# First-layer edge pass: softmax weights handed to VectorE through PSUM, and the destination one-hot built per slot from the SBUF iota

A Trainium2 kernel in raw Bass, reviewed for correctness before it was run.

## The reference

~~~python
import numpy as np
import jax
import jax.numpy as jnp
def _softmax(x, axis=-1):
    return jax.nn.softmax(x, axis=axis)
def _gelu(x):
    return jax.nn.gelu(x, approximate=True)
def _silu(x):
    return jax.nn.silu(x)
def _sigmoid(x):
    return jax.nn.sigmoid(x)
def _layernorm(x, axis=-1, eps=1e-05):
    m = jnp.mean(x, axis=axis, keepdims=True)
    v = jnp.var(x, axis=axis, keepdims=True)
    return (x - m) / jnp.sqrt(v + eps)
def _scatter_add(tgt, idx, src, axis=0):
    return tgt.at[idx].add(src)
def _segment_sum(src, seg, n):
    return jax.ops.segment_sum(src, seg, n)
kernel_name = 'mk_gnn_resnorm_d2_gnn_r8_0d7f06'
def setup_inputs(seed: int=0):
    np.random.seed(seed)
    _w = jnp.asarray
    def _rec_inputs():
        import jax
        import jax.numpy as jnp
        _gk = jax.random.key(seed)
        x = -0.000202 + 1 * jax.random.normal(jax.random.fold_in(_gk, 1), (12500, 128), jnp.float32)
        _s = jax.random.randint(jax.random.fold_in(_gk, 2), (100000,), 0, 12500, jnp.int32)
        _d = jax.random.randint(jax.random.fold_in(_gk, 3), (100000,), 0, 12500, jnp.int32)
        _loop = jnp.arange(12500, dtype=jnp.int32)
        src = jnp.concatenate([_s, _d, _loop])
        dst = jnp.concatenate([_d, _s, _loop])
        _o = jnp.argsort(dst, stable=True)
        src = src[_o]
        dst = dst[_o]
        edge_attr_128 = -4.21973e-05 + 0.999841 * jax.random.normal(jax.random.fold_in(_gk, 11), (212500, 128), jnp.float32)
        return (x, src, dst, edge_attr_128)
    x, src, dst, edge_attr_128 = _rec_inputs()
    def _L0_gnn_setup():
        import jax, jax.numpy as jnp
        import numpy as np
        NUM_HEADS = 8
        BN_EPS = 1e-05
        ATTN_EPS = 1e-06
        key = jax.random.key(seed)
        N, E, D = (6250, 75000, 128)
        ks = jax.random.split(key, 7)
        s = 1.0 / np.sqrt(D).astype(np.float32)
        return {'x': jax.random.normal(ks[0], (N, D), jnp.float32), 'edge_attr': jax.random.normal(ks[1], (E, D), jnp.float32), 'WQ': jax.random.normal(ks[2], (D, D), jnp.float32) * s, 'WK': jax.random.normal(ks[3], (D, D), jnp.float32) * s, 'WV': jax.random.normal(ks[4], (D, D), jnp.float32) * s, 'WE': jax.random.normal(ks[5], (D, D), jnp.float32) * s, 'bn_gamma': jnp.ones((D,), jnp.float32), 'bn_beta': jnp.zeros((D,), jnp.float32), 'edge_index': jax.random.randint(ks[6], (2, E), 0, N, dtype=jnp.int32)}
    _L0_gnn_all = _L0_gnn_setup()
    _L0_gnn_in = {k: v for k, v in _L0_gnn_all.items() if k in ('WQ', 'WK', 'WV', 'WE', 'bn_gamma', 'bn_beta')}
    del _L0_gnn_all
    def _L1_gnn_setup():
        import jax, jax.numpy as jnp
        import numpy as np
        NEG_SLOPE = 0.2
        BN_EPS = 1e-05
        SM_EPS = 1e-16
        def _bn_relu(h, gamma, beta):
            mu = h.mean(axis=0)
            var = ((h - mu) ** 2).mean(axis=0)
            return jax.nn.relu((h - mu) * jax.lax.rsqrt(var + BN_EPS) * gamma + beta)
        N, E, C = (6250, 100000, 128)
        key = jax.random.key(seed)
        ks = jax.random.split(key, 12)
        s = 1.0 / np.sqrt(C)
        return {'x': jax.random.normal(ks[0], (N, C), jnp.float32), 'edge_index': jax.random.randint(ks[1], (2, E), 0, N, jnp.int64), 'W': jax.random.uniform(ks[2], (C, C), jnp.float32, -s, s), 'att_src': jax.random.uniform(ks[3], (C,), jnp.float32, -s, s), 'att_dst': jax.random.uniform(ks[4], (C,), jnp.float32, -s, s), 'bias_gat': jnp.zeros((C,), jnp.float32), 'W1': jax.random.uniform(ks[5], (C, C), jnp.float32, -s, s), 'b1': jax.random.uniform(ks[6], (C,), jnp.float32, -s, s), 'g1': jnp.ones((C,), jnp.float32), 'be1': jnp.zeros((C,), jnp.float32), 'W2': jax.random.uniform(ks[7], (C, C), jnp.float32, -s, s), 'b2': jax.random.uniform(ks[8], (C,), jnp.float32, -s, s), 'g2': jnp.ones((C,), jnp.float32), 'be2': jnp.zeros((C,), jnp.float32)}
    _L1_gnn_all = _L1_gnn_setup()
    _L1_gnn_in = {k: v for k, v in _L1_gnn_all.items() if k in ('W', 'att_src', 'att_dst', 'bias_gat', 'W1', 'b1', 'g1', 'be1', 'W2', 'b2', 'g2', 'be2')}
    del _L1_gnn_all
    return {'x': x, 'src': src, 'dst': dst, 'edge_attr_128': edge_attr_128, 'L0_gnn_WQ': _L0_gnn_in['WQ'], 'L0_gnn_WK': _L0_gnn_in['WK'], 'L0_gnn_WV': _L0_gnn_in['WV'], 'L0_gnn_WE': _L0_gnn_in['WE'], 'L0_gnn_bn_gamma': _L0_gnn_in['bn_gamma'], 'L0_gnn_bn_beta': _L0_gnn_in['bn_beta'], 'L1_gnn_W': _L1_gnn_in['W'], 'L1_gnn_att_src': _L1_gnn_in['att_src'], 'L1_gnn_att_dst': _L1_gnn_in['att_dst'], 'L1_gnn_bias_gat': _L1_gnn_in['bias_gat'], 'L1_gnn_W1': _L1_gnn_in['W1'], 'L1_gnn_b1': _L1_gnn_in['b1'], 'L1_gnn_g1': _L1_gnn_in['g1'], 'L1_gnn_be1': _L1_gnn_in['be1'], 'L1_gnn_W2': _L1_gnn_in['W2'], 'L1_gnn_b2': _L1_gnn_in['b2'], 'L1_gnn_g2': _L1_gnn_in['g2'], 'L1_gnn_be2': _L1_gnn_in['be2']}
def reference(x, src, dst, edge_attr_128, L0_gnn_WQ, L0_gnn_WK, L0_gnn_WV, L0_gnn_WE, L0_gnn_bn_gamma, L0_gnn_bn_beta, L1_gnn_W, L1_gnn_att_src, L1_gnn_att_dst, L1_gnn_bias_gat, L1_gnn_W1, L1_gnn_b1, L1_gnn_g1, L1_gnn_be1, L1_gnn_W2, L1_gnn_b2, L1_gnn_g2, L1_gnn_be2):
    import jax
    import jax.numpy as jnp
    def _L0_gnn_ref(x, edge_attr, WQ, WK, WV, WE, bn_gamma, bn_beta, edge_index):
        import jax, jax.numpy as jnp
        import numpy as np
        NUM_HEADS = 8
        BN_EPS = 1e-05
        ATTN_EPS = 1e-06
        N, D = x.shape
        H = NUM_HEADS
        dh = D // H
        Q = (x @ WQ).reshape(N, H, dh)
        K = (x @ WK).reshape(N, H, dh)
        V = (x @ WV).reshape(N, H, dh)
        Eh = (edge_attr @ WE).reshape(-1, H, dh)
        src, dst = (edge_index[0], edge_index[1])
        score = K[src] * Q[dst] / jnp.sqrt(jnp.float32(dh)) * Eh
        score = jnp.exp(jnp.clip(score.sum(-1, keepdims=True), -5.0, 5.0))
        msg = V[src] * score
        wV = jax.ops.segment_sum(msg, dst, num_segments=N)
        Z = jax.ops.segment_sum(score, dst, num_segments=N)
        h_attn = (wV / (Z + ATTN_EPS)).reshape(N, D)
        h = x + h_attn
        mean = h.mean(axis=0)
        var = jnp.mean((h - mean) ** 2, axis=0)
        return (h - mean) * jax.lax.rsqrt(var + BN_EPS) * bn_gamma + bn_beta
    def _L1_gnn_ref(x, edge_index, W, att_src, att_dst, bias_gat, W1, b1, g1, be1, W2, b2, g2, be2):
        import jax, jax.numpy as jnp
        import numpy as np
        NEG_SLOPE = 0.2
        BN_EPS = 1e-05
        SM_EPS = 1e-16
        def _bn_relu(h, gamma, beta):
            mu = h.mean(axis=0)
            var = ((h - mu) ** 2).mean(axis=0)
            return jax.nn.relu((h - mu) * jax.lax.rsqrt(var + BN_EPS) * gamma + beta)
        N = x.shape[0]
        loops = jnp.arange(N, dtype=edge_index.dtype)
        src = jnp.concatenate([edge_index[0], loops])
        dst = jnp.concatenate([edge_index[1], loops])
        xl = x @ W
        a_src = xl @ att_src
        a_dst = xl @ att_dst
        e = jax.nn.leaky_relu(a_src[src] + a_dst[dst], NEG_SLOPE)
        m = jax.ops.segment_max(e, dst, num_segments=N)
        e = jnp.exp(e - m[dst])
        denom = jax.ops.segment_sum(e, dst, num_segments=N)
        alpha = e / (denom[dst] + SM_EPS)
        out = jax.ops.segment_sum(alpha[:, None] * xl[src], dst, num_segments=N) + bias_gat
        h = _bn_relu(out @ W1 + b1, g1, be1)
        h = _bn_relu(h @ W2 + b2, g2, be2)
        return h + x
    edge_index = jnp.stack([src, dst])
    x = _layernorm(x + _L0_gnn_ref(x, edge_attr_128, L0_gnn_WQ, L0_gnn_WK, L0_gnn_WV, L0_gnn_WE, L0_gnn_bn_gamma, L0_gnn_bn_beta, edge_index), axis=-1)
    x = _layernorm(x + _L1_gnn_ref(x, edge_index, L1_gnn_W, L1_gnn_att_src, L1_gnn_att_dst, L1_gnn_bias_gat, L1_gnn_W1, L1_gnn_b1, L1_gnn_g1, L1_gnn_be1, L1_gnn_W2, L1_gnn_b2, L1_gnn_g2, L1_gnn_be2), axis=-1)
    return x
_drawn_inputs = setup_inputs
def setup_inputs(seed=0):
    import zlib
    import numpy as np
    out = dict(_drawn_inputs(seed))
    spreads = {'L0_gnn_bn_gamma': (1.0, 0.2),
     'L0_gnn_bn_beta': (0.0, 0.1),
     'L1_gnn_bias_gat': (0.0, 0.8),
     'L1_gnn_g1': (1.0, 0.2),
     'L1_gnn_be1': (0.0, 0.279),
     'L1_gnn_g2': (1.0, 0.2),
     'L1_gnn_be2': (0.0, 0.1)}
    factors = {'L1_gnn_b1': 8.0, 'L1_gnn_b2': 8.0}
    for name, (base, spread) in spreads.items():
        noise = np.random.default_rng([zlib.crc32(name.encode()), seed]).standard_normal(out[name].shape)
        drawn = base * np.exp(spread * noise) if base else spread * noise
        out[name] = jnp.asarray(drawn.astype(out[name].dtype))
    for name, factor in factors.items():
        out[name] = (out[name] * factor).astype(out[name].dtype)
    return out
~~~

## The kernel before

This version passed the check below.

Parts that the change does not touch are left out, as marked.

~~~python
from contextlib import ExitStack
import concourse.bass as bass
from concourse import mybir
F32 = mybir.dt.float32
I32 = mybir.dt.int32
ALU = mybir.AluOpType
ACT = mybir.ActivationFunctionType
AX = mybir.AxisListType.X
P = 128
D = 128
H = 8
DH = D // H
N = 12500
E = 212500
G = 512
NG = -(-N // G)
NP = NG * G
T = G // P
NB = NP // P
CE = 512
K = CE // P
U, V = 8, 16
B = 8
STAGES = 3
NC = -(-(-(-E // CE)) // V) * V
CR = 104
CJ = NC // CR
W = 64
SG = N // NG
ROW1 = 132
LAST = E - (NC - 1) * CE
FAR_ROW = 32
SHIFTS = N // W + 1
FAR = 1.0e6
MASKED = -1.0e30
NORM_EPS = 1e-5
PIECES = ((0, 3), (3, 12), (12, NG))
DEN_PIECES = ((0, 2), (2, 9), (9, 17), (17, NG))
XK_PIECES = ((0, 2), (2, 6), (6, 11), (11, 18), (18, NG))
LEAD = 2
DMA_LEAD = 16
ATTN_EPS = 1e-6
SM_EPS = 1e-16
ROW0 = 2 * D + H
SLOPE = 0.2
CLIP = 5.0
# ... lines 47 to 61 left out
def counted(nc, ctx, m, name):
    m["used"].append(ctx.enter_context(nc.semaphore(name)))
    return m["used"][-1]
def over_groups(eng, body):
# ... lines 66 to 68 left out
    body(NG - 1, 0)
def over_groups_ahead(eng, body, slots=2):
    with eng.Fori(0, (NG - 5) // slots) as turn:
        for s in range(slots):
# ... lines 73 to 75 left out
def exists(g):
    return not isinstance(g, int) or g < NG
def over_chunks(eng, body, last, slots):
    turns = last // slots - 1
    with eng.Fori(0, turns) as turn:
# ... lines 81 to 110 left out
def row(ap, i):
    entry = ap[bass.ds(i, 1)]
    return entry.rearrange("a p k d -> p (a k) d") if len(ap.shape) == 4 else entry.rearrange("a p k -> p (a k)")
def before(i, slot, each, slots):
    return (i - slot) * (each // slots)
def landed(i, slot, each, slots):
    return before(i, slot, each, slots) + each
def build(nc, xt, xk, src_cols, dst_rows, dst_cols, edges, weights, vectors, out):
    with ExitStack() as ctx:
        def sb(name, shape, dt=F32):
            return ctx.enter_context(nc.sbuf_tensor(name, shape, dt))
        def dram(name, shape, dt=F32):
            return nc.dram_tensor(name, shape, dt, kind="Internal").ap()
# ... lines 124 to 141 left out
        m["ident"] = sb("ident", [P, P])
        m["iota"] = sb("iota", [P, W])
        m["shifts"] = sb("shifts", [P, SHIFTS])
        m["used"] = []
        m["passed"] = ctx.enter_context(nc.semaphore("passed"))
        m["rows_in"] = [ctx.enter_context(nc.semaphore(f"rows_in{i}")) for i in range(V)]
# ... lines 148 to 162 left out
def edges0(nc, m, xk, src_cols, dst_rows, dst_cols, edges, weights, vectors):
    with ExitStack() as ctx:
        sem = lambda name: counted(nc, ctx, m, name)
        sb = lambda name, shape, dt=F32: ctx.enter_context(nc.sbuf_tensor(name, shape, dt))
        ps = lambda name, shape: ctx.enter_context(nc.psum_tensor(name, shape, F32))
# ... lines 168 to 174 left out
        q_stored = [sem(f"q_stored{s}") for s in range(2)]
        rows = acc[0:CR, 0, 0:CJ * CE].rearrange("p (j e) -> p j e", e=CE)
        low = acc[0:CR, 0, CJ * CE:2 * CJ * CE].rearrange("p (j e) -> p j e", e=CE)
        rows_i = acc[0:CR, 0, 2 * CJ * CE:3 * CJ * CE].bitcast(I32).rearrange("p (j e) -> p j e", e=CE)
        cols_i = acc[:, 0, 3 * CJ * CE:3 * CJ * CE + NC * K].bitcast(I32).rearrange("p (c k) -> p c k", k=K)
        nodes_x = acc[:, 1, :].rearrange("p (g k q) -> p g k q", k=T, q=P)
        base_f = sb("base_f", [P, CJ])
        base_i = sb("base_i", [P, CJ], I32)
        far_f = sb("far_f", [P, CJ])
        far_i = sb("far_i", [P, CJ], I32)
        base_all_i = sb("base_all_i", [P, NC], I32)
        base_all = sb("base_all", [P, NC])
        far_row = sb("far_row", [P, NC + 1])
        kv_out = sb("kv_out", [P, STAGES, T, 2 * D])
        q_out = sb("q_out", [P, 2, T, D])
        kv_rows = m["kv_table"].rearrange("(g p k) d -> g p (k d)", k=T, p=P)
        q_rows = m["q_table"].rearrange("(g p k) d -> g p (k d)", k=T, p=P)
        src_in = [sem(f"src_in{i}") for i in range(2)]
        edge_in = [sem(f"edge_in{u}") for u in range(4)]
        window_in = [sem(f"window_in{u}") for u in range(4)]
        kv_in = m["rows_in"][0:U]
        local_in = [sem(f"local_in{u}") for u in range(4)]
        local_ready, local_stored, line_made = sem("local_ready"), sem("local_stored"), sem("line_made")
        hot_ready, hott_ready = sem("hot_ready"), sem("hott_ready")
        sums_out, turned = sem("sums_out"), sem("spread_and_turned")
        gated, scored = sem("gated"), sem("scored")
        weighed, valued, summed, added = sem("weighed"), sem("valued"), sem("summed"), sem("added")
        mult, clear = sem("mult"), sem("cleared")
        idx = sb("idx", [P, 2, B * K], I32)
        eat = sb("eat", [P, 4, CE])
        qw = sb("qw", [W, 4, D])
        local = sb("local", [W, 4, CE])
        line = sb("line", [P, 1])
        kv = sb("kv_g", [P, U, K, ROW0])
        hot = sb("hot", [P, 4, K, W])
        hott = sb("hott", [W, 2, CE])
        prod = sb("prod", [P, CE])
        score = sb("score", [P, 2, K * H])
        sums = sb("sums", [W, 2, D + H])
        ps_pair = ps("ps_pair", [P, 2, 2, CE])
        ps_eh = ps_pair[:, 0].rearrange("p b (k d) -> p b k d", d=D)
        ps_q = ps_pair[:, 1].rearrange("p b (k d) -> p b k d", d=D)
        ps_sum = ps("ps_sum", [P, 2, CE // 2])
        ps_turn = ps("ps_turn", [P, 2, CE])
        ps_iota = ps("ps_iota", [P, CE])[:, 0:W]
        regs = ctx.enter_context(ExitStack())
        block = ctx.enter_context(nc.Block())
        @block.sync
        def _(sp):
            sp.dma_start(rows_i, dst_rows.rearrange("(p j) e -> p j e", j=CJ)).then_inc(rows_in, 16)
            sp.dma_start(cols_i, dst_cols).then_inc(cols_in, 16)
            def load_src(first, i):
                sp.dma_start(idx[:, i], src_cols[:, bass.ds(first, B * K)]).then_inc(src_in[i], 16)
            def load_edges(c, u):
                sp.dma_start(eat[:, u % 4], edges[bass.ds(c, 1)].rearrange("a d e -> d (a e)")).then_inc(edge_in[u % 4], 16)
            bases = base_registers(sp, regs, V, "sp0_base")
            def load_window(u, j):
                base = known_base(nc, sp, bases[j])
                sp.dma_start(qw[:, u % 4], m["q_table"][bass.ds(base, W), :]).then_inc(window_in[u % 4], 16)
            def load_local(c, u):
                sp.dma_start(local[:, u % 4], m["local_table"][bass.ds(c, 1), :].partition_broadcast(W)).then_inc(local_in[u % 4], 16)
            load_src(0, 0)
            load_src(B * K, 1)
            sp.wait_ge(base_ready, 1)
            sp.dma_start(m["base_table"].rearrange("(p j) -> p j", j=CJ), base_i[0:CR, :]).then_inc(base_stored, 16)
            sp.dma_start(m["far_table"].rearrange("(p j) -> p j", j=CJ), far_i[0:CR, :]).then_inc(base_stored, 16)
            def store_kv(g):
                sp.wait_ge(taken, 2 * g + 2)
                sp.dma_start(kv_rows[g], kv_out[:, g % STAGES].rearrange("p k d -> p (k d)")).then_inc(kv_stored[g % STAGES], 16)
            sp.wait_ge(local_ready, 1)
            sp.dma_start(m["local_table"].rearrange("(p j) e -> p j e", j=CJ), low).then_inc(local_stored, 16)
            for g in range(6):
                store_kv(g)
            sp.wait_ge(base_stored, 32)
            sp.dma_start(m["base_row"][0:1, 0:NC], m["base_table"].unsqueeze(0)).then_inc(base_back, 16)
            sp.dma_start(m["base_row"][FAR_ROW:FAR_ROW + 1, 0:NC], m["far_table"].unsqueeze(0)).then_inc(base_back, 16)
            sp.dma_start(base_all_i[:], m["base_table"].partition_broadcast(P)).then_inc(base_back, 16)
            for g in range(6, NG):
                store_kv(g)
            sp.wait_ge(local_stored, 16)
            for u in range(4):
                load_local(u, u)
                load_edges(u, u)
            for g in range(NG):
# ... lines 259 to 279 left out
        def _(pool):
            nc.gpsimd.memset(m["ident"][:], 0.0).then_inc(ident_zero, 1)
            pool.wait_ge(ident_zero, 1)
            nc.gpsimd.affine_select(out=m["ident"][:], in_=m["ident"][:], compare_op=ALU.not_equal, fill=1.0,
                                    base=0, pattern=[[-1, P]], channel_multiplier=1).then_inc(made, 1)
            nc.gpsimd.iota(m["iota"][:], pattern=[[1, W]], base=0, channel_multiplier=0,
                           allow_small_or_imprecise_dtypes=True).then_inc(made, 1)
            nc.gpsimd.iota(m["shifts"][:], pattern=[[W, SHIFTS]], base=0, channel_multiplier=0,
                           allow_small_or_imprecise_dtypes=True).then_inc(made, 1)
            nc.gpsimd.memset(m["power"][:], -0.5).then_inc(made, 1)
            nc.gpsimd.iota(line[:], pattern=[[0, 1]], base=0, channel_multiplier=1,
                           allow_small_or_imprecise_dtypes=True).then_inc(made, 1)
            pool.wait_ge(scratch_free, 1)
            pool.wait_ge(local_stored, 16)
            nc.gpsimd.memset(acc[:, 0], 0.0).then_inc(clear, 1)
            def gather(c, v, last=False):
                u, i = v % U, v // B
                if u == 0:
# ... lines 298 to 315 left out
        def _(pe):
# ... lines 317 to 349 left out
            def sum_up(c, u):
                b = u % 2
                pe.wait_ge(hot_ready, c + 1)
                pe.wait_ge(valued, c + 1)
                pe.wait_ge(sums_out, c - 1 + LEAD)
                for k in range(K):
                    mm = nc.tensor.matmul(ps_sum[0:W, b, 0:D + H], hot[:, u % 4, k], kv[:, u, k, D:ROW0],
                                          start=(k == 0), stop=(k == K - 1))
                mm.then_inc(summed, 1)
# ... lines 359 to 361 left out
                pe.wait_ge(added, c - 1 + LEAD)
                nc.tensor.matmul(ps_turn[:, b, 0:W], sums[:, b, 0:D], m["ident"][0:W, 0:W], start=True, stop=True)
                nc.tensor.matmul(ps_turn[0:H, b, W:2 * W], sums[:, b, D:D + H], m["ident"][0:W, 0:W],
                                 start=True, stop=True).then_inc(turned, 1)
            spread_out(0, 0, True)
            spread_out(1, 1, True)
            def body(c, u, peeled):
                sum_up(c, u)
                if not (peeled and c + 2 >= NC):
                    spread_out(c + 2, (u + 2) % U)
                turn_sums(c, u)
            over_chunks(pe, body, NC, U)
        @block.scalar
        def _(act):
            act.dma_start(m["w"][:], weights).then_inc(weights_in, 16)
            for piece, (first, end) in enumerate(XK_PIECES):
                act.dma_start(acc[:, 1, first * G:end * G], xk[:, first * G:end * G]).then_inc(xk_in[piece], 16)
            act.dma_start(m["vec"][:], vectors).then_inc(weights_in, 16)
            lead(act, [sums_out], LEAD)
            for g in range(NG):
                if g >= STAGES:
                    act.wait_ge(kv_stored[g % STAGES], 16 * (g // STAGES))
                for half in range(2):
                    act.wait_ge(projected, 2 * g + half + 1)
                    nc.scalar.activation(kv_out[:, g % STAGES, 2 * half:2 * half + 2].rearrange("p k d -> p (k d)"),
                                         ps_pair[:, g % 2, half], ACT.Identity).then_inc(taken, 1)
            for g in range(NG):
                if g >= 2:
                    act.wait_ge(q_stored[g % 2], 16 * (g // 2))
                act.wait_ge(projected, 2 * NG + g + 1)
                nc.scalar.activation(q_out[:, g % 2].rearrange("p k d -> p (k d)"), ps_pair[:, 1 - g % 4 // 2, g % 2],
                                     ACT.Identity, scale=DH ** -0.5).then_inc(taken, 1)
            def keep_sums(c, u):
                b = u % 2
                act.wait_ge(summed, c + 1 + LEAD)
                act.wait_ge(turned, c - 1 + LEAD)
                nc.scalar.copy(sums[:, b], ps_sum[0:W, b, 0:D + H]).then_inc(sums_out, 1)
            def weigh(c, u):
                act.wait_ge(scored, c + 1)
                nc.scalar.activation(kv[:, u, :, 2 * D:ROW0], score[:, u % 2].rearrange("p (k h) -> p k h", h=H),
                                     ACT.Exp).then_inc(weighed, 1)
            weigh(0, 0)
            def body(c, u, peeled):
                keep_sums(c, u)
                if not (peeled and c + 1 >= NC):
                    weigh(c + 1, (u + 1) % U)
            over_chunks(act, body, NC, U)
        @block.vector
        def _(dve):
            do = Steps(dve, step).ordered
            dve.wait_ge(rows_in, 16)
            do(nc.vector.tensor_copy(rows, rows_i))
            do(nc.vector.tensor_scalar(low, rows, 0.0, FAR, ALU.is_lt, ALU.mult))
            do(nc.vector.tensor_tensor(low, low, rows, ALU.add))
            do(nc.vector.tensor_reduce(base_f[0:CR, :], low, AX, ALU.min))
            do(nc.vector.tensor_reduce(far_f[0:CR, :], rows, AX, ALU.max))
            do(nc.vector.tensor_copy(base_i[0:CR, :], base_f[0:CR, :]))
            do(nc.vector.tensor_tensor(far_f[0:CR, :], far_f[0:CR, :], base_f[0:CR, :], ALU.subtract))
            nc.vector.tensor_copy(far_i[0:CR, :], far_f[0:CR, :]).then_inc(base_ready, 1)
            dve.wait_ge(base_ready, 1)
            nc.vector.tensor_tensor(low, rows, base_f[0:CR, :].unsqueeze(2).to_broadcast([CR, CJ, CE]),
                                    ALU.subtract).then_inc(local_ready, 1)
            dve.wait_ge(cols_in, 16)
            do(nc.vector.tensor_copy(m["dst_local"][:], cols_i))
            dve.sem_inc(scratch_free, 1)
            dve.wait_ge(base_back, 48)
            do(nc.vector.tensor_copy(base_all[:], base_all_i[:]))
            do(nc.vector.tensor_tensor(m["dst_local"][:], m["dst_local"][:],
                                       base_all[:].unsqueeze(2).to_broadcast([P, NC, K]), ALU.subtract))
            reach = far_row[FAR_ROW:FAR_ROW + 1]
            do(nc.vector.tensor_copy(reach[:, 0:NC], m["base_row"][FAR_ROW:FAR_ROW + 1, 0:NC]))
            do(nc.vector.tensor_reduce(reach[:, NC:NC + 1], reach[:, 0:NC], AX, ALU.max))
            do(nc.vector.tensor_copy(m["base_row"][FAR_ROW:FAR_ROW + 1, NC:NC + 1], reach[:, NC:NC + 1]))
            dve.wait_ge(made, 5)
            do(nc.vector.memset(ps_turn[:, :, 0:2 * W], 0.0))
            do(nc.vector.tensor_copy(ps_iota, m["iota"][:]))
            lead(dve, [gated, added], LEAD)
            def one_hot(c, u):
                nc.vector.tensor_tensor(hot[:, u % 4],
                                        m["dst_local"][:, bass.ds(c, 1), :].rearrange("p a k -> p (a k)")
                                        .unsqueeze(2).to_broadcast([P, K, W]),
                                        ps_iota.unsqueeze(1).to_broadcast([P, K, W]),
                                        ALU.is_equal).then_inc(hot_ready, 1)
            def one_hot_turned(c, u):
                dve.wait_ge(local_in[u % 4], landed(c, u % 4, 16, 4))
                nc.vector.tensor_scalar(hott[:, u % 2], local[:, u % 4], line[0:W], None, ALU.is_equal).then_inc(hott_ready, 1)
            def attend(c, u):
                b = u % 2
                short = 16 * (K - -(-LAST // P)) if isinstance(c, int) and c == NC - 1 else 0
                flat = lambda v: v.rearrange("p k d -> p (k d)")
                dve.wait_ge(turned, c + 1)
                dve.wait_ge(kv_in[u], landed(c, u, 16 * K, U) - short)
                nc.vector.tensor_tensor(prod[:].rearrange("p (k d) -> p k d", d=D), ps_q[:, b],
                                        kv[:, u, :, 0:D], ALU.mult).then_inc(mult, 1)
                dve.wait_ge(mult, c * 2 + 1)
                nc.vector.tensor_tensor(prod[:], prod[:], flat(ps_eh[:, b]), ALU.mult).then_inc(gated, 1)
                dve.wait_ge(gated, c + 1 + LEAD)
                nc.vector.tensor_reduce(score[:, b], prod[:].rearrange("p (h d) -> p h d", d=DH), AX,
                                        ALU.add).then_inc(mult, 1)
                dve.wait_ge(mult, c * 2 + 2)
                nc.vector.tensor_scalar(score[:, b], score[:, b], CLIP, -CLIP, ALU.min, ALU.max).then_inc(scored, 1)
            def value(c, u):
                dve.wait_ge(weighed, c + 1)
                values = kv[:, u, :, D:2 * D].rearrange("p k (h d) -> p k h d", d=DH)
                nc.vector.tensor_tensor(values, values, kv[:, u, :, 2 * D:ROW0].unsqueeze(3).to_broadcast([P, K, H, DH]),
                                        ALU.mult).then_inc(valued, 1)
            bases = base_registers(dve, regs, U, "dve0_base")
            def add_up(c, u):
                b = u % 2
                window = acc[:, 0:2, bass.ds(known_base(nc, dve, bases[u]), W)]
                dve.wait_ge(turned, c + 1 + LEAD)
                dve.wait_ge(added, c + LEAD)
                nc.vector.tensor_tensor(window, window, ps_turn[:, b, 0:2 * W].rearrange("p (a w) -> p a w", w=W),
                                        ALU.add).then_inc(added, 1)
            for c in range(3):
                one_hot(c, c)
            one_hot_turned(0, 0)
            one_hot_turned(1, 1)
            dve.wait_ge(projected, 3 * NG)
            nc.vector.memset(acc[:, 1], ATTN_EPS).then_inc(clear, 1)
            attend(0, 0)
            one_hot_turned(2, 2)
            value(0, 0)
            dve.wait_ge(clear, 2)
            def body(c, u, peeled):
                if u == 0:
                    load_bases(dve, m, bases, c)
                if not (peeled and c + 1 >= NC):
                    attend(c + 1, (u + 1) % U)
                if not (peeled and c + 3 >= NC):
                    one_hot(c + 3, (u + 3) % U)
                    one_hot_turned(c + 3, (u + 3) % U)
                if not (peeled and c + 1 >= NC):
                    value(c + 1, (u + 1) % U)
                add_up(c, u)
            over_chunks(dve, body, NC, U)
def far_windows0(nc, m, src_cols, edges):
    with ExitStack() as ctx:
        sem = lambda name: counted(nc, ctx, m, name)
        sb = lambda name, shape, dt=F32: ctx.enter_context(nc.sbuf_tensor(name, shape, dt))
        ps = lambda name, shape: ctx.enter_context(nc.psum_tensor(name, shape, F32))
        src_in, edge_in, kv_in = sem("far0_src_in"), sem("far0_edge_in"), sem("far0_kv_in")
        hot_ready, turned, copied = sem("far0_hot_ready"), sem("far0_turned"), sem("far0_copied")
        spread, scored, weighed = sem("far0_spread"), sem("far0_scored"), sem("far0_weighed")
        valued, summed, added, step = sem("far0_valued"), sem("far0_summed"), sem("far0_added"), sem("far0_step")
        idx = sb("far0_idx", [P, K], I32)
        eat = sb("far0_eat", [P, CE])
        qw = sb("far0_qw", [W, D])
        kv = sb("far0_kv", [P, K, 2 * D])
        nodes = sb("far0_nodes", [P, W])
        hot = sb("far0_hot", [P, K, W])
        hott = sb("far0_hott", [W, CE])
        prod, score, pex = sb("far0_prod", [P, K, D]), sb("far0_score", [P, K * H]), sb("far0_pex", [P, K, H])
        ps_hott = ps("far0_ps_hott", [P, CE])
        ps_eh, ps_q, ps_sum = ps("far0_ps_eh", [P, K, D]), ps("far0_ps_q", [P, K, D]), ps("far0_ps_sum", [P, CE])
        block = ctx.enter_context(nc.Block())
        @block.sync
        def _(sp):
            def body(c, j, visit):
                sp.dma_start(idx[:], src_cols[:, at(c, K)]).then_inc(src_in, 16)
                base = window_base(nc, sp, m, c, j)
                sp.dma_start(qw[:], m["q_table"][bass.ds(base, W), :]).then_inc(edge_in, 16)
                sp.dma_start(eat[:], edges[bass.ds(c, 1)].rearrange("a d e -> d (a e)")).then_inc(edge_in, 16)
                sp.wait_ge(added, visit * 2)
            over_far_windows(sp, m, body)
        @block.gpsimd
        def _(pool):
            def body(c, j, visit):
                pool.wait_ge(src_in, visit * 16)
                alone(pool, m["passed"])
                for k in range(K):
                    nc.gpsimd.indirect_dma_start(
                        out=kv[:, k], out_offset=None, in_=m["kv_table"],
                        in_offset=bass.IndirectOffsetOnAxis(ap=idx[:, k:k + 1], axis=0)).then_inc(kv_in, 16)
            over_far_windows(pool, m, body)
        @block.tensor
        def _(pe):
            def body(c, j, visit):
                pe.wait_ge(edge_in, visit * 32)
                pe.wait_ge(hot_ready, visit)
                alone(pe, m["passed"])
                for k in range(K):
                    mm = nc.tensor.transpose(ps_hott[0:W, at(k, P)], hot[:, k], m["ident"][:])
                mm.then_inc(turned, 1)
                pe.wait_ge(copied, visit)
# ... lines 547 to 561 left out
        def _(act):
            def body(c, j, visit):
                act.wait_ge(turned, visit)
                nc.scalar.copy(hott[:], ps_hott[0:W, :]).then_inc(copied, 1)
                act.wait_ge(scored, visit)
                nc.scalar.activation(pex[:].rearrange("p k h -> p (k h)"), score[:], ACT.Exp).then_inc(weighed, 1)
            over_far_windows(act, m, body)
        @block.vector
        def _(dve):
            dve.sem_inc(step, 4)
            def body(c, j, visit):
# ... lines 573 to 575 left out
                nc.vector.tensor_tensor(hot[:], m["dst_local"][:, bass.ds(c, 1), :].rearrange("p a k -> p (a k)")
                                        .unsqueeze(2).to_broadcast([P, K, W]),
                                        nodes[:].unsqueeze(1).to_broadcast([P, K, W]),
                                        ALU.is_equal).then_inc(hot_ready, 1)
                dve.wait_ge(spread, visit)
                dve.wait_ge(kv_in, visit * (16 * K))
                do(nc.vector.tensor_tensor(prod[:], ps_q[:], kv[:, :, 0:D], ALU.mult))
                do(nc.vector.tensor_tensor(prod[:], prod[:], ps_eh[:], ALU.mult))
                do(nc.vector.tensor_reduce(score[:], prod[:].rearrange("p k (h d) -> p (k h) d", d=DH), AX, ALU.add))
                nc.vector.tensor_scalar(score[:], score[:], CLIP, -CLIP, ALU.min, ALU.max).then_inc(scored, 1)
                dve.wait_ge(weighed, visit)
                values = kv[:, :, D:2 * D].rearrange("p k (h d) -> p k h d", d=DH)
                nc.vector.tensor_tensor(values, values, pex[:].unsqueeze(3).to_broadcast([P, K, H, DH]),
# ... lines 589 to 611 left out
def nodes0(nc, m, xt):
    with ExitStack() as ctx:
        done_with, m["used"] = m["used"], []
        sem = lambda name: counted(nc, ctx, m, name)
        sb = lambda name, shape, dt=F32: ctx.enter_context(nc.sbuf_tensor(name, shape, dt))
        ps = lambda name, shape: ctx.enter_context(nc.psum_tensor(name, shape, F32))
# ... lines 618 to 750 left out
        def _(dve):
            do = Steps(dve, h_step).ordered
            nc.vector.tensor_copy(heads[:].rearrange("p (b d) -> p b d", d=DH),
                                  m["ident"][0:H, 0:H].unsqueeze(2).to_broadcast([H, H, DH])).then_inc(heads_made, 1)
            nc.vector.memset(over_d[:], 1.0 / D).then_inc(prepared, 1)
            nc.vector.tensor_scalar(centre_w[:], m["ident"][:], 1.0 / D, None, ALU.subtract).then_inc(prepared, 1)
            do(nc.vector.memset(waug[:], 0.0))
            do(nc.vector.tensor_copy(waug[:, 0:D], w[:, W1G]))
# ... lines 759 to 781 left out
            do(nc.vector.bn_aggr(mv[:], stats[:].rearrange("p g s -> p (g s)")))
            nc.vector.tensor_scalar(mv[:, 1:2], mv[:, 1:2], NORM_EPS, None, ALU.add).then_inc(bn_var, 1)
            dve.wait_ge(bn_dev, 1)
            nc.vector.tensor_tensor(scale[:], dev[:], vec[:, GAMMA0:GAMMA0 + 1], ALU.mult).then_inc(scale_ready, 1)
# ... lines 786 to 791 left out
            def add_eps(g):
                dve.wait_ge(var_made, g + 1)
                if g >= 2:
                    dve.wait_ge(ln_dev, g - 1)
                nc.vector.tensor_scalar(lvar[:, g % 2], ps_small[:, g % 2, 0:T], NORM_EPS, None, ALU.add).then_inc(ln_var, 1)
            def scale_rows(g):
                dve.wait_ge(ln_dev, g + 1)
# ... lines 799 to 802 left out
                nc.vector.tensor_tensor(xl[:, g % 4], ps_xl[:, at(g % 2, T), 0:ROW1],
                                        rate[:, at(g, T)].unsqueeze(2).to_broadcast([P, T, ROW1]), ALU.mult).then_inc(scaled, 1)
            do(nc.vector.tensor_tensor(shift[:], mv[:, 0:1], scale[:], ALU.mult))
            nc.vector.tensor_tensor(shift[:], vec[:, BETA0:BETA0 + 1], shift[:], ALU.subtract).then_inc(shift_ready, 1)
# ... lines 807 to 818 left out
def edges1(nc, m, src_cols):
    with ExitStack() as ctx:
        sem = lambda name: ctx.enter_context(nc.semaphore(name))
        sb = lambda name, shape, dt=F32: ctx.enter_context(nc.sbuf_tensor(name, shape, dt))
        ps = lambda name, shape: ctx.enter_context(nc.psum_tensor(name, shape, F32))
# ... lines 824 to 860 left out
        def _(sp):
            def load_src(first, i):
                sp.dma_start(idx[:, i], src_cols[:, bass.ds(first, B * K)]).then_inc(src_in[i], 16)
            bases = base_registers(sp, regs, U, "sp1_base")
            def load_window(u):
                base = known_base(nc, sp, bases[u])
                sp.dma_start(adw[:, u], m["ad_row"][bass.ds(base, W)].partition_broadcast(P)).then_inc(ad_in[u], 16)
            load_src(0, 0)
            load_src(B * K, 1)
# ... lines 870 to 893 left out
        def _(pool):
            def gather(c, u, last=False):
                if u % B == 0:
                    pool.wait_ge(src_in[u // B], landed(c, u, 16, V))
# ... lines 898 to 972 left out
        def _(act):
# ... lines 974 to 983 left out
            def weigh(c, u, j, first=False):
# ... lines 985 to 987 left out
                if not first:
                    act.wait_ge(summed, c - 1 + LEAD)
                nc.scalar.copy(third[:, bass.ds(base, W)], newm[:, b]).then_inc(max_written, 1)
                nc.scalar.activation(fade[:, u % 4], drop[:, b], ACT.Exp)
                nc.scalar.activation(pw[:, b], lg[:, u % 4], ACT.Exp).then_inc(weighed, 1)
            def logits(c, u, first=False):
                if not first:
                    act.wait_ge(weighed, c - 3 + LEAD)
                act.wait_ge(ad_in[u % U], landed(c, u % U, 16, U))
                short = 16 * (K - -(-LAST // P)) if isinstance(c, int) and c == NC - 1 else 0
                act.wait_ge(xl_in[u], landed(c, u, 16 * K, V) + past[u] - short)
                for k in range(K):
                    last = nc.scalar.activation(raw[:, u % 4, k], adw[:, u % U], ACT.Identity, bias=xg[:, u, k, D:D + 1])
                last.then_inc(summed_logit, 1)
            for c in range(4):
                logits(c, c, True)
# ... lines 1004 to 1016 left out
        def _(dve):
            nc.vector.memset(ones, 1.0).then_inc(set_up, 1)
            nc.vector.tensor_copy(ps_iota, m["iota"][:]).then_inc(set_up, 1)
            dve.wait_ge(set_up, 2)
            nc.vector.tensor_tensor(self_logit, both[:, :, 0], both[:, :, 1], ALU.add).then_inc(self_step, 1)
# ... lines 1022 to 1076 left out
            def sum_slots(c, u):
                dve.wait_ge(weighed, c + 1 + LEAD)
                nc.vector.tensor_reduce(pws[:, u % 2], pw[:, u % 2].rearrange("p k w -> p w k"), AX,
                                        ALU.add).then_inc(slots_summed, 1)
            def rescale(c, u, j):
                window = acc[:, 0:2, bass.ds(known_base(nc, dve, bases[j]), W)]
                dve.wait_ge(weighed, c + 1 + LEAD)
                nc.vector.tensor_tensor(window, window, fade[:, u % 4].unsqueeze(1).to_broadcast([P, 2, W]),
                                        ALU.mult).then_inc(rescaled, 1)
# ... lines 1086 to 1125 left out
def far_windows1(nc, m, src_cols):
    with ExitStack() as ctx:
        sem = lambda name: ctx.enter_context(nc.semaphore(name))
        sb = lambda name, shape, dt=F32: ctx.enter_context(nc.sbuf_tensor(name, shape, dt))
        ps = lambda name, shape: ctx.enter_context(nc.psum_tensor(name, shape, F32))
# ... lines 1131 to 1147 left out
        def _(sp):
            def body(c, j, visit):
                sp.dma_start(idx[:], src_cols[:, at(c, K)]).then_inc(src_in, 16)
                base = window_base(nc, sp, m, c, j)
                sp.dma_start(adw[:], m["ad_row"][bass.ds(base, W)].partition_broadcast(P)).then_inc(ad_in, 16)
                sp.wait_ge(added, visit)
            over_far_windows(sp, m, body)
# ... lines 1155 to 1165 left out
        def _(pe):
            pe.wait_ge(ones_set, 1)
            def body(c, j, visit):
# ... lines 1169 to 1172 left out
                nc.tensor.matmul(ps_max[:, 0:W], col[:].to_broadcast([W, P]), m["ident"][0:W, 0:W],
                                 start=True, stop=True).then_inc(spread, 1)
                pe.wait_ge(weighed, visit)
                for k in range(K):
                    nc.tensor.matmul(ps_sum[:, 0:W], xg[:, k, 0:D], pw[:, k], start=(k == 0), stop=(k == K - 1))
# ... lines 1178 to 1182 left out
        def _(act):
            def body(c, j, visit):
                act.wait_ge(ad_in, visit * 16)
                act.wait_ge(xl_in, visit * (16 * K))
                for k in range(K):
                    last = nc.scalar.activation(lg[:, k], adw[:], ACT.Identity, bias=xg[:, k, D:D + 1])
                last.then_inc(summed_logit, 1)
                base = window_base(nc, act, m, c, j)
                act.wait_ge(shifted, visit)
                nc.scalar.activation(fade[:], drop[:], ACT.Exp)
                nc.scalar.copy(third[:, bass.ds(base, W)], newm[:])
                nc.scalar.activation(pw[:], lg[:], ACT.Exp).then_inc(weighed, 1)
            over_far_windows(act, m, body)
        @block.vector
        def _(dve):
            nc.vector.memset(ones[:], 1.0).then_inc(ones_set, 1)
            dve.sem_inc(step, 6)
            def body(c, j, visit):
# ... lines 1201 to 1219 left out
                window = acc[:, 0:2, bass.ds(base, W)]
                dve.wait_ge(weighed, visit)
                do(nc.vector.tensor_tensor(window, window, fade[:].unsqueeze(1).to_broadcast([P, 2, W]), ALU.mult))
                dve.wait_ge(summed, visit)
# ... lines 1224 to 1227 left out
def nodes1(nc, m, out):
    with ExitStack() as ctx:
        sem = lambda name: ctx.enter_context(nc.semaphore(name))
        sb = lambda name, shape, dt=F32: ctx.enter_context(nc.sbuf_tensor(name, shape, dt))
        ps = lambda name, shape: ctx.enter_context(nc.psum_tensor(name, shape, F32))
# ... lines 1233 to 1262 left out
        def _(sp):
            sp.dma_start(m["den_row1"].unsqueeze(0), acc[0:1, 1, :]).then_inc(den_out, 16)
            sp.wait_ge(den_out, 16)
            sp.dma_start(den[:], m["den_row1"].rearrange("(p n) -> p n", p=P)).then_inc(den_in, 16)
# ... lines 1267 to 1355 left out
        def _(dve):
            dve.wait_ge(bias_made, 1)
            nc.vector.tensor_tensor(bias[:], ps_bias[:, 0:1], vec[:, B1:B1 + 1], ALU.add).then_inc(bias_ready, 1)
            nc.vector.tensor_scalar(centre1[:], m["ident"][:], 1.0 / D, None, ALU.subtract).then_inc(centres_made, 1)
            nc.vector.tensor_scalar(centre2[:], m["ident"][:], 1.0 / D, 2.0, ALU.subtract, ALU.mult).then_inc(centres_made, 1)
            dve.wait_ge(den_in, 16)
            nc.vector.tensor_scalar(den[:], den[:], SM_EPS, None, ALU.add).then_inc(den_step, 1)
            dve.wait_ge(den_step, 1)
            nc.vector.reciprocal(den[:], den[:]).then_inc(inverted, 1)
# ... lines 1365 to 1381 left out
            do(nc.vector.bn_aggr(mv[:, 0], stats[:].rearrange("p g s -> p (g s)")))
            nc.vector.tensor_scalar(mv[:, 0, 1:2], mv[:, 0, 1:2], NORM_EPS, None, ALU.add).then_inc(bn_var, 1)
            dve.wait_ge(bias_ready, 1)
            do(nc.vector.tensor_tensor(mean[:], mv[:, 0, 0:1], bias[:], ALU.add))
# ... lines 1386 to 1407 left out
            do(nc.vector.bn_aggr(mv[:, 1], stats[:].rearrange("p g s -> p (g s)")))
            nc.vector.tensor_scalar(mv[:, 1, 1:2], mv[:, 1, 1:2], NORM_EPS, None, ALU.add).then_inc(bn_var, 1)
            dve.wait_ge(bn_dev, 2)
            batch_norm_scale(nc, do, mv[:, 1], dev[:, 1:2], scale[:, 1:2], shift[:, 1:2], vec[:, G2:G2 + 1],
# ... lines 1412 to 1432 left out
_WEIGHTS = ["L0_gnn_WQ", "L0_gnn_WK", "L0_gnn_WV", "L0_gnn_WE", "L1_gnn_W", "L1_gnn_W1", "L1_gnn_W2"]
_VECTORS = ["L0_gnn_bn_gamma", "L0_gnn_bn_beta", "L1_gnn_att_src", "L1_gnn_att_dst", "L1_gnn_bias_gat", "L1_gnn_b1",
            "L1_gnn_g1", "L1_gnn_be1", "L1_gnn_b2", "L1_gnn_g2", "L1_gnn_be2"]
def kernel(**inputs):
# ... lines 1437 to 1454 left out
    args = [nc.dram_tensor(f"in_{n}", a.shape, mybir.dt.from_np(a.dtype), kind="ExternalInput").ap()
            for n, a in arrays.items()]
    out = nc.dram_tensor("out", (NP, D), F32, kind="ExternalOutput").ap()
# ... lines 1458 to 1461 left out
~~~

## The change

The edge loop of the first layer gives the PSUM bank that held a copy of the iota to the exponentiated attention scores instead. ScalarE writes each chunk's weights twice: beside the gathered rows in `kv`, where the summing matmul takes them, and into `ps_weights`, from which VectorE scales the values. The one-hot becomes K `tensor_scalar` compares of the SBUF iota against a per-partition slot value, so that the single-source instruction with source and destination in SBUF can use a faster VectorE mode. `value` then has only one SBUF input.

~~~diff
--- before.py
+++ after.py
@@ -215,9 +215,9 @@
         ps_eh = ps_pair[:, 0].rearrange("p b (k d) -> p b k d", d=D)
         ps_q = ps_pair[:, 1].rearrange("p b (k d) -> p b k d", d=D)
         ps_sum = ps("ps_sum", [P, 2, CE // 2])
         ps_turn = ps("ps_turn", [P, 2, CE])
-        ps_iota = ps("ps_iota", [P, CE])[:, 0:W]
+        ps_weights = ps("ps_weights", [P, CE])[:, 0:K * H].rearrange("p (k h) -> p k h", h=H)
         regs = ctx.enter_context(ExitStack())
         block = ctx.enter_context(nc.Block())
         @block.sync
         def _(sp):
@@ -397,10 +397,11 @@
                 act.wait_ge(turned, c - 1 + LEAD)
                 nc.scalar.copy(sums[:, b], ps_sum[0:W, b, 0:D + H]).then_inc(sums_out, 1)
             def weigh(c, u):
                 act.wait_ge(scored, c + 1)
-                nc.scalar.activation(kv[:, u, :, 2 * D:ROW0], score[:, u % 2].rearrange("p (k h) -> p k h", h=H),
-                                     ACT.Exp).then_inc(weighed, 1)
+                scores = score[:, u % 2].rearrange("p (k h) -> p k h", h=H)
+                nc.scalar.activation(kv[:, u, :, 2 * D:ROW0], scores, ACT.Exp)
+                nc.scalar.activation(ps_weights, scores, ACT.Exp).then_inc(weighed, 1)
             weigh(0, 0)
             def body(c, u, peeled):
                 keep_sums(c, u)
                 if not (peeled and c + 1 >= NC):
@@ -433,16 +434,14 @@
             do(nc.vector.tensor_reduce(reach[:, NC:NC + 1], reach[:, 0:NC], AX, ALU.max))
             do(nc.vector.tensor_copy(m["base_row"][FAR_ROW:FAR_ROW + 1, NC:NC + 1], reach[:, NC:NC + 1]))
             dve.wait_ge(made, 5)
             do(nc.vector.memset(ps_turn[:, :, 0:2 * W], 0.0))
-            do(nc.vector.tensor_copy(ps_iota, m["iota"][:]))
             lead(dve, [gated, added], LEAD)
             def one_hot(c, u):
-                nc.vector.tensor_tensor(hot[:, u % 4],
-                                        m["dst_local"][:, bass.ds(c, 1), :].rearrange("p a k -> p (a k)")
-                                        .unsqueeze(2).to_broadcast([P, K, W]),
-                                        ps_iota.unsqueeze(1).to_broadcast([P, K, W]),
-                                        ALU.is_equal).then_inc(hot_ready, 1)
+                slots = m["dst_local"][:, bass.ds(c, 1), :].rearrange("p a k -> p (a k)")
+                for k in range(K):
+                    last = nc.vector.tensor_scalar(hot[:, u % 4, k], m["iota"][:], slots[:, k:k + 1], None, ALU.is_equal)
+                last.then_inc(hot_ready, 1)
             def one_hot_turned(c, u):
                 dve.wait_ge(local_in[u % 4], landed(c, u % 4, 16, 4))
                 nc.vector.tensor_scalar(hott[:, u % 2], local[:, u % 4], line[0:W], None, ALU.is_equal).then_inc(hott_ready, 1)
             def attend(c, u):
@@ -462,9 +461,9 @@
                 nc.vector.tensor_scalar(score[:, b], score[:, b], CLIP, -CLIP, ALU.min, ALU.max).then_inc(scored, 1)
             def value(c, u):
                 dve.wait_ge(weighed, c + 1)
                 values = kv[:, u, :, D:2 * D].rearrange("p k (h d) -> p k h d", d=DH)
-                nc.vector.tensor_tensor(values, values, kv[:, u, :, 2 * D:ROW0].unsqueeze(3).to_broadcast([P, K, H, DH]),
+                nc.vector.tensor_tensor(values, values, ps_weights.unsqueeze(3).to_broadcast([P, K, H, DH]),
                                         ALU.mult).then_inc(valued, 1)
             bases = base_registers(dve, regs, U, "dve0_base")
             def add_up(c, u):
                 b = u % 2
~~~

## The check

The check is the build for the chip, then a run in the instruction-level simulator with its race detector on. The run must end, and the outputs must be finite and agree with the reference within bounds. The ways it can end:

A. it passes
B. a data race: two accesses to the same memory (SBUF, PSUM or DRAM) that nothing orders, a PSUM bank conflict among them
C. a semaphore race: a wait that different increments can meet, or an increment or clear that is not ordered with a wait and can change what the wait sees
D. deadlock or hang: instructions wait on each other for ever, whether the build finds the cycle, the simulator stops, or the run times out
E. NaN or inf turns up in an output or on the way
F. wrong values: finite, but they differ from the reference by more than the check allows
G. a read of memory that was never written or still holds another tile's data, or an access out of bounds
H. the build refuses the kernel: no space, an operand or instruction that the hardware rules do not allow, or a check of the builder such as low-precision accumulation
I. the chip stops the program with an error

## The review, before the run

**`ps_weights` has one copy, so its reuse comes first.** ScalarE writes it in `weigh(c)` and VectorE reads it in `value(c)`.
- Read after write: `dve.wait_ge(weighed, c + 1)`. The increment sits on the second activation, the one that writes the bank.
- Write after read: `weigh(c+1)` waits `act.wait_ge(scored, c + 2)`, and the last instruction of `attend(c+1)` makes that increment. VectorE runs `value(0, 0)` before `body(0)` calls `attend(1)`. After that, `body(c)` runs `attend(c+1)`, `one_hot(c+3)`, `value(c+1)`, `add_up(c)`, and `attend(c+2)` comes only in `body(c+1)`. So `value(c)` always precedes the `scored` increment that lets `weigh(c+1)` in. One copy is enough.
- This edge has no semaphore between `value(c)` and `attend(c+1)`. It rests on VectorE finishing in order; the Trainium skill's PSUM page calls that queue strict FIFO.

**First activation without an increment.** PE reads `kv[:, u, k, D:ROW0]` after `valued`, which follows `weighed` from the second activation. The earlier ScalarE write is covered by the later one's completion. The passing version already does this in the second layer: `fade` is written with no increment, then `pw` carries `weighed`, and `rescale` reads `fade` after that wait.

**Score buffer.** Both activations read `score[:, u % 2]`. `attend(c+2)` overwrites that slot after `value(c)` has waited on `weighed`, now on the second activation. Safe.

**Banks.** `ps_pair` takes 4, `ps_sum` 1, `ps_turn` 2 and `ps_weights` 1: eight, as before. Only ScalarE and VectorE touch the new one, in the order above.

**Counts.** `weighed` still rises once per chunk and `hot_ready` once per chunk, on the compare for k = 3. The wait cycle among the engines is unchanged.

**One-hot slots.** `one_hot(c+3)` overwrites the slot that `sum_up(c-1)` read. `attend(c+1)`, just before, waits `turned >= c+2`. Two early increments from `spread_out` plus one per `turn_sums` make that `turn_sums(c-1)`, which follows `sum_up(c-1)`. All four compares come after that wait.

**Iota and slot values.** VectorE waits `made, 5`, and Pool makes exactly five increments. `dst_local` is finished through `do(...)`, so the pointer scalar does not read a fresh unsynchronised result. Dropping the `ps_iota` copy removes one ordered step; the preceding `memset` of `ps_turn` is itself ordered before `lead(dve, ...)`. No visible use of `ps_iota` remains in this function.

**Shapes.** `ps_weights` is [P, 4, 8], fully written each trip, fp32. Broadcast to [P, 4, 8, 16], it is the only PSUM input of `value`. `hot[:, u % 4, k]` and `m["iota"]` are both [P, 64]; `slots[:, k:k+1]` is [P, 1]. All operands start at partition 0, so the quadrant hazards on the skill's VectorE page do not arise.

**Last chunk.** NC = 416 and LAST = 20. The shortened gather and its stale rows are treated as before; the same scores are exponentiated.

**Numerics.** Same Exp on the same input, both outputs fp32. The equality compare has the same operands. No change in value is expected.

**Least trusted place.** `slots[:, k:k+1]` is a pointer scalar whose address depends on the loop variable, at four offsets per chunk. The pointer scalars visible elsewhere, such as `line[0:W]`, are static. A builder that took register addresses only for tensor operands, or that ran short of registers, would refuse it. Dynamic slices of `dst_local` already work as tensor operands, and nothing shown forbids one as a scalar. Next is the FIFO-only edge on `ps_weights`.

Chances: A 80%, B 7%, C 1%, D 1%, E 1%, F 2%, G 1%, H 6%, I 1%.

Forecast: A

## The result

The version passed the check. It also gave the right result on a Trainium2 chip.

## An earlier try

An earlier version of this change failed with a data race:

~~~text
PsumBankConflict: PSUM bank conflict (core 0): Activation WRITE(ps_const) and the earlier DVE READ(ps_const) both use PSUM bank 7, partitions 0-31, and nothing orders them: the earlier instruction is DVE instruction #34 and engine Activation is only synchronized with DVE instructions through #33. Two engines may not access one 2048-byte PSUM bank within the same 32-partition quadrant at the same time, reads included and whether or not their bytes overlap (here partitions 0-127 on DVE and 0-127 on Activation): the bank is one single-ported RAM per partition and the hardware does not arbitrate. On trn2 the NEFF runs to completion and NRT reports TRAINIUM_NC_ERROR_TYPE_PSUM_COLLISION (NRT_EXEC_COMPLETED_WITH_ERR, code 1004), a colliding read can return corrupted data and a colliding Activation or DVE write is mostly dropped; measured for every pairing of a PE write, an Activation read or write and a DVE read or write in one block, clean across quadrants and across banks. Order the two with a semaphore wait, or put them on different banks. (neuron-cc's scheduler fences such pairs, in a pass concourse does not run; Tile serializes the accesses to each PSUM bank.)
[cut]
~~~

From that version to this one:

~~~diff
--- before.py
+++ after.py
@@ -210,21 +210,19 @@
         hott = sb("hott", [W, 2, CE])
         prod = sb("prod", [P, CE])
         score = sb("score", [P, 2, K * H])
         sums = sb("sums", [W, 2, D + H])
         ps_pair = ps("ps_pair", [P, 2, 2, CE])
         ps_eh = ps_pair[:, 0].rearrange("p b (k d) -> p b k d", d=D)
         ps_q = ps_pair[:, 1].rearrange("p b (k d) -> p b k d", d=D)
         ps_sum = ps("ps_sum", [P, 2, CE // 2])
         ps_turn = ps("ps_turn", [P, 2, CE])
-        ps_const = ps("ps_const", [P, CE])
-        ps_iota = ps_const[:, 0:W]
-        ps_weights = ps_const[:, W:W + 2 * K * H].rearrange("p (b k h) -> p b k h", k=K, h=H)
+        ps_weights = ps("ps_weights", [P, CE])[:, 0:K * H].rearrange("p (k h) -> p k h", h=H)
         regs = ctx.enter_context(ExitStack())
         block = ctx.enter_context(nc.Block())
         @block.sync
         def _(sp):
             sp.dma_start(rows_i, dst_rows.rearrange("(p j) e -> p j e", j=CJ)).then_inc(rows_in, 16)
             sp.dma_start(cols_i, dst_cols).then_inc(cols_in, 16)
             def load_src(first, i):
                 sp.dma_start(idx[:, i], src_cols[:, bass.ds(first, B * K)]).then_inc(src_in[i], 16)
             def load_edges(c, u):
@@ -396,19 +394,19 @@
             def keep_sums(c, u):
                 b = u % 2
                 act.wait_ge(summed, c + 1 + LEAD)
                 act.wait_ge(turned, c - 1 + LEAD)
                 nc.scalar.copy(sums[:, b], ps_sum[0:W, b, 0:D + H]).then_inc(sums_out, 1)
             def weigh(c, u):
                 act.wait_ge(scored, c + 1)
                 scores = score[:, u % 2].rearrange("p (k h) -> p k h", h=H)
                 nc.scalar.activation(kv[:, u, :, 2 * D:ROW0], scores, ACT.Exp)
-                nc.scalar.activation(ps_weights[:, u % 2], scores, ACT.Exp).then_inc(weighed, 1)
+                nc.scalar.activation(ps_weights, scores, ACT.Exp).then_inc(weighed, 1)
             weigh(0, 0)
             def body(c, u, peeled):
                 keep_sums(c, u)
                 if not (peeled and c + 1 >= NC):
                     weigh(c + 1, (u + 1) % U)
             over_chunks(act, body, NC, U)
         @block.vector
         def _(dve):
             do = Steps(dve, step).ordered
@@ -431,26 +429,24 @@
             do(nc.vector.tensor_copy(base_all[:], base_all_i[:]))
             do(nc.vector.tensor_tensor(m["dst_local"][:], m["dst_local"][:],
                                        base_all[:].unsqueeze(2).to_broadcast([P, NC, K]), ALU.subtract))
             reach = far_row[FAR_ROW:FAR_ROW + 1]
             do(nc.vector.tensor_copy(reach[:, 0:NC], m["base_row"][FAR_ROW:FAR_ROW + 1, 0:NC]))
             do(nc.vector.tensor_reduce(reach[:, NC:NC + 1], reach[:, 0:NC], AX, ALU.max))
             do(nc.vector.tensor_copy(m["base_row"][FAR_ROW:FAR_ROW + 1, NC:NC + 1], reach[:, NC:NC + 1]))
             dve.wait_ge(made, 5)
             do(nc.vector.memset(ps_turn[:, :, 0:2 * W], 0.0))
-            do(nc.vector.tensor_copy(ps_iota, m["iota"][:]))
             lead(dve, [gated, added], LEAD)
             def one_hot(c, u):
-                nc.vector.tensor_tensor(hot[:, u % 4],
-                                        m["dst_local"][:, bass.ds(c, 1), :].rearrange("p a k -> p (a k)")
-                                        .unsqueeze(2).to_broadcast([P, K, W]),
-                                        ps_iota.unsqueeze(1).to_broadcast([P, K, W]),
-                                        ALU.is_equal).then_inc(hot_ready, 1)
+                slots = m["dst_local"][:, bass.ds(c, 1), :].rearrange("p a k -> p (a k)")
+                for k in range(K):
+                    last = nc.vector.tensor_scalar(hot[:, u % 4, k], m["iota"][:], slots[:, k:k + 1], None, ALU.is_equal)
+                last.then_inc(hot_ready, 1)
             def one_hot_turned(c, u):
                 dve.wait_ge(local_in[u % 4], landed(c, u % 4, 16, 4))
                 nc.vector.tensor_scalar(hott[:, u % 2], local[:, u % 4], line[0:W], None, ALU.is_equal).then_inc(hott_ready, 1)
             def attend(c, u):
                 b = u % 2
                 short = 16 * (K - -(-LAST // P)) if isinstance(c, int) and c == NC - 1 else 0
                 flat = lambda v: v.rearrange("p k d -> p (k d)")
                 dve.wait_ge(turned, c + 1)
                 dve.wait_ge(kv_in[u], landed(c, u, 16 * K, U) - short)
@@ -460,19 +456,19 @@
                 nc.vector.tensor_tensor(prod[:], prod[:], flat(ps_eh[:, b]), ALU.mult).then_inc(gated, 1)
                 dve.wait_ge(gated, c + 1 + LEAD)
                 nc.vector.tensor_reduce(score[:, b], prod[:].rearrange("p (h d) -> p h d", d=DH), AX,
                                         ALU.add).then_inc(mult, 1)
                 dve.wait_ge(mult, c * 2 + 2)
                 nc.vector.tensor_scalar(score[:, b], score[:, b], CLIP, -CLIP, ALU.min, ALU.max).then_inc(scored, 1)
             def value(c, u):
                 dve.wait_ge(weighed, c + 1)
                 values = kv[:, u, :, D:2 * D].rearrange("p k (h d) -> p k h d", d=DH)
-                nc.vector.tensor_tensor(values, values, ps_weights[:, u % 2].unsqueeze(3).to_broadcast([P, K, H, DH]),
+                nc.vector.tensor_tensor(values, values, ps_weights.unsqueeze(3).to_broadcast([P, K, H, DH]),
                                         ALU.mult).then_inc(valued, 1)
             bases = base_registers(dve, regs, U, "dve0_base")
             def add_up(c, u):
                 b = u % 2
                 window = acc[:, 0:2, bass.ds(known_base(nc, dve, bases[u]), W)]
                 dve.wait_ge(turned, c + 1 + LEAD)
                 dve.wait_ge(added, c + LEAD)
                 nc.vector.tensor_tensor(window, window, ps_turn[:, b, 0:2 * W].rearrange("p (a w) -> p a w", w=W),
                                         ALU.add).then_inc(added, 1)
~~~

## Which parts matter

Each of these was run through the same check:

- the change without its part at lines 401 to 402 (from `nc.scalar.activation(kv[:, u, :, 2 * D:ROW0], score[:, u % 2].rearrang`) of the kernel before: read memory that it had not written, or went out of bounds ("RuntimeError: Attempt to read data for psum tensor ps_weights (id: 4) accessed memory that's uninitialized")

## Why

**The bank has one user pattern left.** The earlier try kept the iota copy and the weights in one tensor: `ps_iota = ps_const[:, 0:W]` and `ps_weights` in the columns after it. PSUM is full: `ps_pair` 4 banks, `ps_sum` 1, `ps_turn` 2 and this one make 8, so the two shared a bank. The detector reported Activation's write against DVE instruction #34, with Activation synchronized only through #33.

Those numbers can be counted out, taking VectorE tensor instructions from 1 in this block and leaving out waits, `sem_inc` and register loads:
- The setup through the `ps_iota` copy is 17.
- Three `one_hot` make 18–20, two `one_hot_turned` 21–22, and the `acc` memset 23.
- `attend(0)` is 24–27, `one_hot_turned(2)` 28, `value(0)` 29.
- In `body(0)`, `attend(1)` is 30–33 and `one_hot(3)` is 34.

So #33 is the clip that raises `scored` to 2 and releases `weigh(1)`. #34 is the iota read right after it, free to overlap that write. The columns were disjoint, which does not matter for a bank.

This version removes that read: each compare takes `m["iota"][:]` from SBUF. In the loop only `weigh` writes the bank and only `value` reads it.

**The single copy of the weights is enough.**
- `value(c)` waits `dve.wait_ge(weighed, c + 1)` before it reads.
- `weigh(c+1)` waits for `scored >= c + 2`, which only the end of `attend(c+1)` gives.
- In VectorE's program `value(c)` stands before `attend(c+1)`: `value(0, 0)` precedes the loop, and later each `value(c+1)` is in `body(c)` while `attend(c+2)` opens `body(c+1)`.

ScalarE waits on no semaphore that `value` raises directly, so along this path the in-order VectorE queue carries the edge. There is also a chain through PE: `sum_up(c)` waits for `valued >= c + 1` and raises `summed`, and `keep_sums(c)`, which stands before `weigh(c+1)` on ScalarE, has `act.wait_ge(summed, c + 1 + LEAD)` (the start count that `LEAD` stands for is set in lines left out). The detector's "through #33" fits both, since `value(0)` is #29. A second slot in the same bank would free nothing, since the bank rule still demands the order. Moving `attend(c+1)` ahead of `value(c)` would remove the order through `scored` and leave the chain through PE to carry it (not run).

**Both activations are covered by one increment.** `weighed` rises on the second activation, the one that writes `ps_weights`. The first, into `kv`, comes earlier on ScalarE. PE reads those columns only after `valued`, which follows `weighed`. Had the increment sat on the first activation, `value` could have read the bank before the new weights arrived (not run). The same increment protects `score[:, b]`: `attend(c+2)` comes after `value(c)` has seen it.

**The second write is necessary.** With the old `weigh` put back, the simulator stopped with "Attempt to read data for psum tensor ps_weights (id: 4) accessed memory that's uninitialized". The activation is the only writer of what `value` reads. It covers all 4 × 8 fp32 columns each trip.

**The one-hot keeps its meaning and count.** Four compares fill the four slots of `hot[:, u % 4]`, with the same iota and slot values as before. `last.then_inc(hot_ready, 1)` still raises the semaphore once per chunk, matching `pe.wait_ge(hot_ready, c + 1)`. Inside the `k` loop the increment would have come four times per chunk, so that wait would no longer show that a chunk's slots are written; `sum_up` would then lean on its wait for `valued`, since `value(c)` follows `one_hot(c)` on VectorE (not run).

**Not settled.** No run isolates the one-hot part, the in-order edge or the place of the increment. No timing is shown, so any gain in speed is open.

## On a chip

The version also gave the right result on a Trainium2 chip, so the dynamic pointer scalar and the PSUM-fed multiply work there as built. A simulator pass alone would not show how close the two engines' accesses to the bank come in real time; the Trainium skill's page "PSUM — Partial Sum Buffer" says a collision there makes the run end with an error status and can corrupt data. Nothing shown gives the speed.

## The review in hindsight

The forecast was right. The step that decided it was the walk through VectorE's order: "So `value(c)` always precedes the `scored` increment that lets `weigh(c+1)` in." It uses the actual sequence in `body` and the preamble, and with in-order completion on VectorE it gives an order for both the reuse of the bytes and the bank rule.

One gap is that the review says the reuse of `ps_weights` "rests on VectorE finishing in order" and misses the second order, from `valued` through `sum_up(c)` and `summed` to `keep_sums(c)`, which stands before `weigh(c+1)`. Another: the review treats the removal of `ps_iota` lightly, as a change that "removes one ordered step", and says of the bank only that "Only ScalarE and VectorE touch the new one, in the order above." The earlier try shows that this removal is what makes the bank safe. A bank-level list of VectorE reads would have brought it out: `one_hot(c+3)` comes directly after `attend(c+1)`, inside the interval in which `weigh(c+1)` may write.

The two places it trusted least both held. The register-addressed pointer scalar built and ran correctly, and the detector reported nothing on `ps_weights`, though the chain through PE orders the same pair, so the run does not test the in-order edge alone.

## What to carry to other kernels

When a second engine starts writing a PSUM bank, list every access of the other engines to that whole bank, constants in other columns included, and find the order for each. An access placed just after the instruction that releases the writer is unordered with it unless some other wait orders the two, even if all earlier ones are safe. When the order of a read before a write rests on a later instruction of the reading engine, look also for a chain of waits through a third engine, note which of the two holds, and check again when code moves across the releasing instruction. Where one increment stands for two writes of one in-order engine, check that it sits on the later one.
